# Low-rank row product of the composed matrix: column-tiled partial sums plus an adder matmul, with matching buffers, job order and semaphore bookkeeping

A Trainium2 kernel in raw Bass, reviewed for correctness before it was run.

## The reference

~~~python
import numpy as np
import jax
import jax.numpy as jnp
def _softmax(x, axis=-1):
    return jax.nn.softmax(x, axis=axis)
def _gelu(x):
    return jax.nn.gelu(x, approximate=True)
def _silu(x):
    return jax.nn.silu(x)
def _sigmoid(x):
    return jax.nn.sigmoid(x)
def _layernorm(x, axis=-1, eps=1e-05):
    m = jnp.mean(x, axis=axis, keepdims=True)
    v = jnp.var(x, axis=axis, keepdims=True)
    return (x - m) / jnp.sqrt(v + eps)
def _scatter_add(tgt, idx, src, axis=0):
    return tgt.at[idx].add(src)
def _segment_sum(src, seg, n):
    return jax.ops.segment_sum(src, seg, n)
kernel_name = 'mk_cond_resid_d4_seqx_r4_a14864'
def setup_inputs(seed: int=0):
    np.random.seed(seed)
    _w = jnp.asarray
    def _rec_inputs():
        import jax
        import jax.numpy as jnp
        _rk = jax.random.key(seed)
        x = -0.0003929 + 0.9999 * jax.random.normal(jax.random.fold_in(_rk, 1), (64, 64, 1024), jnp.float32)
        _lenS = 64 - jax.random.randint(jax.random.fold_in(_rk, 7), (64,), 0, max(1, 64 // 4) + 1, jnp.int32)
        _lenS2 = 64 - jax.random.randint(jax.random.fold_in(_rk, 8), (64,), 0, max(1, 64 // 4) + 1, jnp.int32)
        itok_B_8_3872 = jax.random.randint(jax.random.fold_in(_rk, 11), (64,), 8, 3873, jnp.int32)
        itok_B_0_7 = jax.random.randint(jax.random.fold_in(_rk, 12), (64,), 0, 8, jnp.int32)
        itok_B_0_2 = jax.random.randint(jax.random.fold_in(_rk, 13), (64,), 0, 3, jnp.int32)
        condB_codebook = -0.0625 + 0.715345 * jax.random.normal(jax.random.fold_in(_rk, 14), (64,), jnp.float32)
        return (x, itok_B_8_3872, itok_B_0_7, itok_B_0_2, condB_codebook)
    x, itok_B_8_3872, itok_B_0_7, itok_B_0_2, condB_codebook = _rec_inputs()
    def _L0_cond_setup():
        import math
        import jax, jax.numpy as jnp
        import numpy as np
        H, N, B, L = (64, 64, 16, 1024)
        DT_MIN, DT_MAX = (0.001, 0.1)
        def _get_kernel(log_dt, C, log_A_real, A_imag, length):
            Cc = C[..., 0] + 1j * C[..., 1]
            dt = jnp.exp(log_dt)
            A = -jnp.exp(log_A_real) + 1j * A_imag
            dtA = A * dt[:, None]
            P = dtA[:, :, None] * jnp.arange(length, dtype=jnp.float32)
            Cs = Cc * (jnp.exp(dtA) - 1.0) / A
            K = 2.0 * jnp.einsum('hn,hnl->hl', Cs, jnp.exp(P)).real
            return K
        key = jax.random.key(seed)
        ks = jax.random.split(key, 6)
        u = jax.random.normal(ks[0], (B, H, L), dtype=jnp.float32)
        length = jax.random.randint(ks[1], (B,), 0, L)
        log_dt = jax.random.uniform(ks[2], (H,), dtype=jnp.float32) * (math.log(DT_MAX) - math.log(DT_MIN)) + math.log(DT_MIN)
        C = jax.random.normal(ks[3], (H, N, 2), dtype=jnp.float32)
        log_A_real = jnp.log(0.5 * jnp.ones((H, N), dtype=jnp.float32))
        A_imag = math.pi * jnp.broadcast_to(jnp.arange(N, dtype=jnp.float32), (H, N))
        D = jax.random.normal(ks[4], (H,), dtype=jnp.float32)
        return {'u': u, 'length': length, 'log_dt': log_dt, 'C': C, 'log_A_real': log_A_real, 'A_imag': A_imag, 'D': D}
    _L0_cond_all = _L0_cond_setup()
    _L0_cond_in = {k: v for k, v in _L0_cond_all.items() if k in ('log_dt', 'C', 'log_A_real', 'A_imag', 'D')}
    del _L0_cond_all
    def _L1_cond_setup():
        import jax, jax.numpy as jnp
        import numpy as np
        TOP_K = 2
        LANG_BIAS = 5.0
        SCALING = 32.0 / 16.0
        LANGUAGE_PAD_ID = -1
        key = jax.random.key(seed)
        ks = jax.random.split(key, 6)
        B, T, D, O, E, R = (4, 512, 1024, 1024, 8, 16)
        x = jax.random.normal(ks[0], (B, T, D), dtype=jnp.float32)
        language_ids = jax.random.randint(ks[1], (B,), 0, E).astype(jnp.int64)
        W = jax.random.normal(ks[2], (O, D), dtype=jnp.float32) * (1.0 / np.sqrt(D))
        Wr = jax.random.normal(ks[3], (E, D), dtype=jnp.float32) * (1.0 / np.sqrt(D))
        A = jax.random.normal(ks[4], (E, R, D), dtype=jnp.float32) * (1.0 / np.sqrt(D))
        Bm = jax.random.normal(ks[5], (O, R), dtype=jnp.float32) * 0.0
        Bm = jnp.broadcast_to(Bm, (E, O, R)) + jax.random.normal(ks[5], (E, O, R), dtype=jnp.float32) * 0.02
        return {'x': x, 'language_ids': language_ids, 'W': W, 'Wr': Wr, 'A': A, 'B': Bm}
    _L1_cond_all = _L1_cond_setup()
    _L1_cond_in = {k: v for k, v in _L1_cond_all.items() if k in ('W', 'Wr', 'A', 'B')}
    del _L1_cond_all
    def _L2_cond_setup():
        import jax, jax.numpy as jnp
        import numpy as np
        B, S, D_IN, D_OUT = (4, 512, 1024, 1024)
        R, NUM_LABELERS = (32, 5)
        LORA_SCALING = 16 / 32
        key = jax.random.key(seed)
        k1, k2, k3, k4, k5 = jax.random.split(key, 5)
        x = jax.random.normal(k1, (B, S, D_IN), dtype=jnp.float32)
        labeler_index = jax.random.randint(k2, (B,), 0, NUM_LABELERS, dtype=jnp.int64)
        W = jax.random.normal(k3, (D_OUT, D_IN), dtype=jnp.float32) * 0.02
        lora_A = jax.random.normal(k4, (NUM_LABELERS, D_IN, R), dtype=jnp.float32) * 0.02
        lora_B_w = jax.random.normal(k5, (D_OUT, R), dtype=jnp.float32) * 0.02
        return {'x': x, 'labeler_index': labeler_index, 'W': W, 'lora_A': lora_A, 'lora_B_w': lora_B_w}
    _L2_cond_all = _L2_cond_setup()
    _L2_cond_in = {k: v for k, v in _L2_cond_all.items() if k in ('W', 'lora_A', 'lora_B_w')}
    del _L2_cond_all
    def _L3_cond_setup():
        import jax, jax.numpy as jnp
        import numpy as np
        GROUP = 128
        LORA_ALPHA = 32.0
        LORA_RANK = 64
        key = jax.random.key(seed)
        k1, k2, k3, k4 = jax.random.split(key, 4)
        O, I = (1024, 1024)
        x = jax.random.normal(k1, (4, 512, I), dtype=jnp.float32)
        weight = jax.random.normal(k2, (O, I), dtype=jnp.float32) * 0.02
        wg = weight.reshape(O, I // GROUP, GROUP)
        scale_log = jnp.log(jnp.clip(jnp.max(jnp.abs(wg), axis=2, keepdims=True), 1e-05))
        codebook = jnp.array([-1.0, -0.25, 0.0, 1.0], dtype=jnp.float32)
        lora_A = jax.random.normal(k3, (LORA_RANK, I), dtype=jnp.float32) * 0.02
        lora_B = jax.random.normal(k4, (O, LORA_RANK), dtype=jnp.float32) * 0.02
        return {'x': x, 'weight': weight, 'scale_log': scale_log, 'codebook': codebook, 'lora_A': lora_A, 'lora_B': lora_B}
    _L3_cond_all = _L3_cond_setup()
    _L3_cond_in = {k: v for k, v in _L3_cond_all.items() if k in ('weight', 'scale_log', 'lora_A', 'lora_B')}
    del _L3_cond_all
    return {'x': x, 'itok_B_8_3872': itok_B_8_3872, 'itok_B_0_7': itok_B_0_7, 'itok_B_0_2': itok_B_0_2, 'condB_codebook': condB_codebook, 'L0_cond_log_dt': _L0_cond_in['log_dt'], 'L0_cond_C': _L0_cond_in['C'], 'L0_cond_log_A_real': _L0_cond_in['log_A_real'], 'L0_cond_A_imag': _L0_cond_in['A_imag'], 'L0_cond_D': _L0_cond_in['D'], 'L1_cond_W': _L1_cond_in['W'], 'L1_cond_Wr': _L1_cond_in['Wr'], 'L1_cond_A': _L1_cond_in['A'], 'L1_cond_B': _L1_cond_in['B'], 'L2_cond_W': _L2_cond_in['W'], 'L2_cond_lora_A': _L2_cond_in['lora_A'], 'L2_cond_lora_B_w': _L2_cond_in['lora_B_w'], 'L3_cond_weight': _L3_cond_in['weight'], 'L3_cond_scale_log': _L3_cond_in['scale_log'], 'L3_cond_lora_A': _L3_cond_in['lora_A'], 'L3_cond_lora_B': _L3_cond_in['lora_B']}
def reference(x, itok_B_8_3872, itok_B_0_7, itok_B_0_2, condB_codebook, L0_cond_log_dt, L0_cond_C, L0_cond_log_A_real, L0_cond_A_imag, L0_cond_D, L1_cond_W, L1_cond_Wr, L1_cond_A, L1_cond_B, L2_cond_W, L2_cond_lora_A, L2_cond_lora_B_w, L3_cond_weight, L3_cond_scale_log, L3_cond_lora_A, L3_cond_lora_B):
    import jax
    import jax.numpy as jnp
    def _L0_cond_ref(u, length, log_dt, C, log_A_real, A_imag, D):
        import math
        import jax, jax.numpy as jnp
        import numpy as np
        H, N, B, L = (64, 64, 16, 1024)
        DT_MIN, DT_MAX = (0.001, 0.1)
        def _get_kernel(log_dt, C, log_A_real, A_imag, length):
            Cc = C[..., 0] + 1j * C[..., 1]
            dt = jnp.exp(log_dt)
            A = -jnp.exp(log_A_real) + 1j * A_imag
            dtA = A * dt[:, None]
            P = dtA[:, :, None] * jnp.arange(length, dtype=jnp.float32)
            Cs = Cc * (jnp.exp(dtA) - 1.0) / A
            K = 2.0 * jnp.einsum('hn,hnl->hl', Cs, jnp.exp(P)).real
            return K
        Bq, Hq, Lq = u.shape
        mask = (jnp.arange(Lq) < length[:, None]).astype(u.dtype)
        u_m = u * mask[:, None, :]
        kernel = _get_kernel(log_dt, C, log_A_real, A_imag, Lq)
        n = 2 * Lq
        k_f = jnp.fft.rfft(kernel, n=n)
        u_f = jnp.fft.rfft(u_m, n=n)
        y = jnp.fft.irfft(u_f * k_f, n=n)[..., :Lq]
        y = y + u_m * D[:, None]
        return y * mask[:, None, :]
    def _L1_cond_ref(x, language_ids, W, Wr, A, B):
        import jax, jax.numpy as jnp
        import numpy as np
        TOP_K = 2
        LANG_BIAS = 5.0
        SCALING = 32.0 / 16.0
        LANGUAGE_PAD_ID = -1
        base = jnp.einsum('btd,od->bto', x, W)
        E = Wr.shape[0]
        logits = jnp.einsum('btd,ed->bte', x.astype(jnp.float32), Wr.astype(jnp.float32))
        expert_targets = language_ids
        valid = expert_targets >= 0
        tgt = jnp.where(valid, expert_targets, 0)
        bias = jax.nn.one_hot(tgt, E, dtype=logits.dtype) * LANG_BIAS
        bias = jnp.where(valid[:, None], bias, 0.0)
        logits = logits + bias[:, None, :]
        topw, topi = jax.lax.top_k(logits, TOP_K)
        weights = jax.nn.softmax(topw, axis=-1)
        gates = jnp.sum(jax.nn.one_hot(topi, E, dtype=weights.dtype) * weights[..., None], axis=-2)
        gates = gates.astype(x.dtype)
        h = jnp.einsum('btd,erd->bter', x, A)
        lora_out = jnp.einsum('bter,bte,eor->bto', h, gates, B)
        return base + SCALING * lora_out
    def _L2_cond_ref(x, labeler_index, W, lora_A, lora_B_w):
        import jax, jax.numpy as jnp
        import numpy as np
        B, S, D_IN, D_OUT = (4, 512, 1024, 1024)
        R, NUM_LABELERS = (32, 5)
        LORA_SCALING = 16 / 32
        base = jnp.einsum('bsi,oi->bso', x, W)
        labelers_A = lora_A[labeler_index]
        low = jnp.einsum('bsi,bir->bsr', x, labelers_A)
        delta = jnp.einsum('bsr,or->bso', low, lora_B_w) * LORA_SCALING
        return base + delta
    def _L3_cond_ref(x, weight, scale_log, codebook, lora_A, lora_B):
        import jax, jax.numpy as jnp
        import numpy as np
        GROUP = 128
        LORA_ALPHA = 32.0
        LORA_RANK = 64
        O, I = weight.shape
        lora_delta = lora_B @ lora_A * (LORA_ALPHA / LORA_RANK)
        cb = codebook / jnp.clip(jnp.max(jnp.abs(codebook)), 1e-08)
        scale = jnp.exp(scale_log)
        wg = (weight + lora_delta).reshape(O, I // GROUP, GROUP)
        normalized = wg / scale
        thresholds = (cb[:-1] + cb[1:]) * 0.5
        idx = jnp.searchsorted(thresholds, normalized, side='left')
        quantized = cb[idx]
        w = jax.lax.stop_gradient(quantized - normalized) + normalized
        w_q = (w * scale).reshape(O, I)
        w_eff = w_q + lora_delta
        return x @ w_eff.T
    x = x + _L0_cond_ref(x, itok_B_8_3872, L0_cond_log_dt, L0_cond_C, L0_cond_log_A_real, L0_cond_A_imag, L0_cond_D)
    x = x + _L1_cond_ref(x, itok_B_0_7, L1_cond_W, L1_cond_Wr, L1_cond_A, L1_cond_B)
    x = x + _L2_cond_ref(x, itok_B_0_2, L2_cond_W, L2_cond_lora_A, L2_cond_lora_B_w)
    x = x + _L3_cond_ref(x, L3_cond_weight, L3_cond_scale_log, condB_codebook, L3_cond_lora_A, L3_cond_lora_B)
    return x
_drawn_inputs = setup_inputs
def setup_inputs(seed=0):
    import zlib
    import numpy as np
    out = dict(_drawn_inputs(seed))
    spreads = {'L0_cond_log_A_real': (-0.6931471824645996, 0.2)}
    factors = {}
    for name, (base, spread) in spreads.items():
        noise = np.random.default_rng([zlib.crc32(name.encode()), seed]).standard_normal(out[name].shape)
        drawn = base * np.exp(spread * noise) if base else spread * noise
        out[name] = jnp.asarray(drawn.astype(out[name].dtype))
    for name, factor in factors.items():
        out[name] = (out[name] * factor).astype(out[name].dtype)
    return out
~~~

## The kernel before

This version passed the check below.

Parts that the change does not touch are left out, as marked.

~~~python
from contextlib import ExitStack
import math
import concourse.bass as bass
from concourse import mybir
F32 = mybir.dt.float32
F32R = mybir.dt.float32r
I32 = mybir.dt.int32
U32 = mybir.dt.uint32
U8 = mybir.dt.uint8
ALU = mybir.AluOpType
ACT = mybir.ActivationFunctionType
AX_X = mybir.AxisListType.X
P = 128
BANK = 512
MAGIC = 12582912.0
LN2_HI, LN2_LO = 0.693145751953125, 1.42860682030941723e-6
TWO_PI = (6.28125, 0.0019350051879882812, 3.0199157663446e-07)
BIG = 3.0e38
def resid_stack_kernel(nc, x, lengths, languages, labels, codebook, log_dt, C_ri, log_A_real, A_imag, D_skip,
                       W1, Wr, A_lang, B_lang, W2, A_lab, B_lab, W3, scale_log, A3_lora, B3_lora, out):
    B, H, L = x.shape
    N = A_imag.shape[1]
    NC = L // P
    E, R, _ = A_lang.shape
    ER = E * R
    NL, _, RL = A_lab.shape
    LR = NL * RL
    R3 = A3_lora.shape[0]
    K_CODES = codebook.shape[0]
    HB = 2
    TILES = H // HB
    SPAN = 32
    LOWC = ER + E + LR
    C_H, C_LOG, C_LOW = L, L + ER, L + ER + E
    MW = L + LOWC
    EW = L + ER
    KP = 2 * P
    PARTS = P // SPAN
    MULT = SPAN + 2 * PARTS + 2
    assert (B, N, ER, LR, HB * B, L // SPAN) == (64, 64, 128, 160, P, SPAN)
    MT = EW // P
    kpad = nc.dram_tensor("kpad", [H, 2, KP], F32, kind="Internal").ap()
    cursor = [(nc.sbuf_base + 31) // 32 * 32]
    def place(name, shape, dt, at=None):
        off = cursor[0] if at is None else at
        size = 4 * math.prod(shape[1:])
        t = nc.alloc_sbuf_tensor_at(name, shape, dt, offset=off)
        cursor[0] = off + (size + 31) // 32 * 32
        return t
    QUARTERS = 4
    QO = L // QUARTERS
    QT_TILES = QO // P
    QCOLS = QT_TILES * L
    FIXED = 4
    ident = place("ident", [P, P], F32)
    iota = place("iota", [P, K_CODES], F32)
    mask = place("mask", [P, NC, B], I32)
    langbias = place("langbias", [P, E], F32)
    labsel = place("labsel", [P, NL], F32)
    region_m = cursor[0]
    Mh = place("Mh", [P, NC, MW], F32R)
    Ml = place("Ml", [P, NC, MW], F32R)
    R1h = place("R1h", [P, L], F32R)
    R1l = place("R1l", [P, L], F32R)
    R2s = place("R2s", [3 * RL, L], F32R)
    BLh = place("BLh", [P, LR], F32R)
    BLl = place("BLl", [P, LR], F32R)
    region_carry = cursor[0]
    QT = place("QT", [P, NC, EW], F32)
    region_lowrank = cursor[0]
    at_QT = region_lowrank - 4 * NC * EW
    LAp = place("LAp", [P, MT, LR], F32)
    AT = place("AT", [P, NC, ER + E], F32)
    after_lowrank = region_lowrank + 4 * (NC * QO + 2 * QO)
    assert cursor[0] <= after_lowrank
    cursor[0] = after_lowrank
    Bw3 = place("Bw3", [P, NC, 3 * RL], F32)
    A3 = [place("A3a", [P, NC, QO], F32)]
    region_q = cursor[0]
    vq = place("vq", [P, QT_TILES, L], F32)
    dq = [place(f"dq{n}", [P, QT_TILES, L], F32) for n in range(2)]
    step_t = place("step_t", [P, 2, 1024], F32)
    qq = [place(f"quant{q}", [P, QT_TILES, L], F32) for q in range(QUARTERS)]
    tau = place("tau", [P, K_CODES + 1], F32)
    cb = place("cb", [P, K_CODES], F32)
    steps = place("steps", [P, 2, K_CODES], F32)
    n_steps = place("n_steps", [1, 1], I32)
    tabs = place("tabs", [P, 4, H], F32)
    mrow = place("mrow", [P, MULT], F32)
    Drow = place("Drow", [1, H], F32)
    half_pi = place("half_pi", [P, 1], F32)
    fixed_tau = place("fixed_tau", [P, FIXED], F32)
    fixed_rise = place("fixed_rise", [P, FIXED], F32)
    scale3 = place("scale3", [P, NC, NC], F32)
    inv_scale3 = place("inv_scale3", [P, NC, NC], F32)
    assert cursor[0] <= nc.sbuf_usable_end, cursor[0]
    E1 = place("E1", [P, NC, EW], F32, at=region_m)
    A2 = place("A2", [P, NC, L], F32)
    LA = place("LA", [P, NC, NL, RL], F32)
# ... lines 100 to 103 left out
    assert cursor[0] <= region_carry, (cursor[0], region_carry)
    A3.append(place("A3b", [P, NC, QO], F32, at=region_lowrank))
    m32 = place("m32", [P, 2, QO], F32)
    assert cursor[0] <= after_lowrank
    over = [nc.alloc_sbuf_tensor_at(f"above{n}", [P, FIXED, QCOLS], U8, offset=at)
             for n, at in enumerate((region_q - 4 * NC * QO, region_q + 4 * (3 * QCOLS + 2 * 1024)))]
    scale8 = place("scale8", [NC, P * NC], F32, at=region_q + 4 * (4 * QCOLS + 2 * 1024))
    B3n = place("B3n", [P, NC, R3], F32, at=region_q + 4 * (5 * QCOLS + 2 * 1024))
    A3raw = place("A3raw", [R3, L], F32, at=region_q + 4 * (6 * QCOLS + 2 * 1024))
    HH = H // 2
    C_U, C_W, C_CHUNK = slice(SPAN, SPAN + PARTS), slice(SPAN + PARTS, SPAN + 2 * PARTS), SPAN + 2 * PARTS
# ... lines 115 to 127 left out
    toep = place("toep", [P, HB, 2, P], F32R, at=at_turns)
    Vt = place("Vt", [P, H, SPAN], F32, at=region_q - 4 * NC * QO)
    A_nat = place("A_nat", [P, L], F32, at=region_carry + 4 * 2 * EW)
    Wr_nat = place("Wr_nat", [E, L], F32)
    BwIn = place("BwIn", [P, NC, RL], F32)
    len_i = place("len_i", [P, B], I32)
    len_f = place("len_f", [P, B], F32)
# ... lines 135 to 153 left out
    CB = NC * B
    SB = CB - B
    at_quant2, at_quant3 = (region_q + 4 * (n * QCOLS + 2 * 1024) for n in (5, 6))
    X = place("X", [P, HB, HB * NC, SPAN], F32, at=at_quant2)
    XT = place("XT", [P, HB, HB * NC, SPAN], F32)
    assert cursor[0] <= at_quant3
    QB = place("QB", [P, HB, PARTS, SPAN], F32, at=at_quant3)
    QC = place("QC", [P, HB, PARTS, SPAN], F32)
# ... lines 162 to 168 left out
    ZZ = place("ZZ", [P, NC - 1, 2, B], F32, at=at_expo)
    SK = place("SK", [P, HB, SB], F32)
# ... lines 171 to 176 left out
    SL_ROWS = NC // HB
    Sl = Sl_strip[:, :, 0:SB // SL_ROWS]
    O = place("O", [P, L], F32, at=region_lowrank)
# ... lines 180 to 183 left out
    hgTl = place("hgTl", [P, P], F32R)
    lowm = place("lowm", [P, NL, RL], F32)
    low3 = place("low3", [P, 3, RL], F32)
    lowTs = place("lowTs", [3 * RL, P], F32R)
    assert cursor[0] <= region_lowrank + 4 * NC * QO, (cursor[0], region_lowrank)
    with ExitStack() as ctx:
        bank = [ctx.enter_context(nc.psum_tensor(f"bank{n}", [P, BANK], F32)) for n in range(8)]
        def sem(name):
            return ctx.enter_context(nc.semaphore(name))
# ... lines 193 to 197 left out
        kpad_stored = sem("kpad_stored")
        ident_ready, consts_ready, pool_step, bw_ready, e1_ready, a2_ready = (
            sem("ident_ready"), sem("consts_ready"), sem("pool_step"), sem("bw_ready"), sem("e1_ready"), sem("a2_ready"))
        dve_step, act_step, stage_full, stage_free = sem("dve_step"), sem("act_step"), sem("stage_full"), sem("stage_free")
        places_ready, sel_ready, early_done = sem("places_ready"), sem("sel_ready"), sem("early_done")
# ... lines 203 to 210 left out
        qt_full, qt_free, a3_ready = sem("qt_full"), sem("qt_free"), sem("a3_ready")
        m_full, m_taken, m_lo, lowrank_hi, lowrank_lo = sem("m_full"), sem("m_taken"), sem("m_lo"), sem("lowrank_hi"), sem("lowrank_lo")
        passed = {e: sem(f"waits_passed_{e}") for e in ("dve", "pool")}
        def hold(eng, name):
            eng.sem_inc(passed[name], 1)
        def deltas(q):
            return [("delta", q, n) for n in range(2 * QT_TILES)]
        order = [("w2t", 0, 0), ("w2t", 0, 1), ("scale",), ("qt0", 0), ("codesT",), ("qt0", 1), ("codes",), ("w2t", 1, 0), ("w2t", 1, 1)]
        order += [("qt", 1, 0), ("b3t", 0), ("b3t", 1), ("qt", 1, 1)] + deltas(0) + [("w2t", 2, 0), ("w2t", 2, 1), ("qt", 1, 2)]
        order += [("at", 0), ("at", 1), ("wrt",)]
        between = {2: deltas(1)[:2], 3: deltas(1)[2:], 5: [("nat4",)] + deltas(2)[:2], 6: deltas(2)[2:]}
        for kt in range(2, NC):
            order += [("qt", kt, 0), ("qt", kt, 1)]
            if kt == 2:
                order += [("qt", 0, 3), ("qt", 1, 3)]
            if kt + 1 < NC:
                order += [("w2t", kt + 1, 0), ("w2t", kt + 1, 1)]
            order += between.get(kt, []) + [("qt", kt, 2), ("qt", kt, 3)]
        order += deltas(3)[:2]
        for mt in range(MT):
            order += [("lap", mt)] + ([("a3", 0, mt)] if mt < 4 else [])
        order += deltas(3)[2:]
        for q in range(QUARTERS):
            for mt in range(MT + 1):
                order += [("m", q, mt)]
                if q + 1 < QUARTERS and mt in (3, 5, 7, 8):
                    order += [("a3", q + 1, (3, 5, 7, 8).index(mt))]
        jobs = [j for j in order if j[0] not in ("b3t", "qt0", "qt", "m")]
        jobno = {j: n for n, j in enumerate(jobs)}
        mno = {j: n for n, j in enumerate(j for j in order if j[0] == "m")}
        LAST_Q = QUARTERS - 1
        M_LAST = mno["m", LAST_Q, 0]
        KERN_IN = 6
        def m_bank(n):
            return bank[2 + n % 6 if n < M_LAST else 4 + n % 4]
        def m_before(n):
            return max([k + 1 for k in range(n) if m_bank(k) is m_bank(n)], default=0)
        def stage(j):
            return bank[jobno[j] % 2]
        def m_parts(q, mt):
            cols = slice(q * QO, (q + 1) * QO)
            if mt == MT:
                return slice(0, 3 * RL), R2s[:, cols], None
            if mt == NC:
                return slice(0, P), R1h[:, cols], R1l[:, cols]
            return slice(0, P), Mh[:, mt, cols], Ml[:, mt, cols]
        x_loaded, xt_loaded, out_stored = sem("x_loaded"), sem("xt_loaded"), sem("out_stored")
        toep_loaded = sem("toep_loaded")
        end_taken = sem("end_taken")
        X_LOADS = HB * P // SPAN
# ... lines 261 to 283 left out
        LAST = TILES - 1
        Q_STEPS = 3
        SCAN_STEPS = 12
        PARTS3 = ((0, 0), (0, 1), (1, 0))
        with nc.Block() as block:
            @block.sync
            def _(sp):
                def store(i):
# ... lines 292 to 305 left out
                def load_w3(q, t):
                    sp.dma_start(vq[:, t, :], W3[q * QO + t * P:q * QO + (t + 1) * P, :]).then_inc(ld_w3[t], 16)
                sp.dma_start(cb[:, :], bass.AP(codebook.tensor, 0, [[0, P], [1, K_CODES]])).then_inc(ld_codes, 16)
                sp.dma_start(scale8[:, :], scale_log.rearrange("(t p) g a -> t (p g a)", p=P)).then_inc(ld_scale, 16)
# ... lines 310 to 324 left out
                sp.dma_start(Wr_nat[:, :], Wr).then_inc(ld_rank, 16)
                sp.dma_start(BwIn[:, :, :], B_lab.rearrange("(t p) r -> p t r", p=P)).then_inc(ld_rank, 16)
                next_w2(3)
                sp.wait_ge(consts_ready, 1)
# ... lines 329 to 373 left out
            def _(pool):
# ... lines 375 to 425 left out
                def madd(out, a, scale, b):
                    w = out.shape[1]
                    step(pool.tensor_scalar(nx[:, 6, 0:w], a, scale, None, ALU.mult))
                    step(pool.tensor_tensor(out, nx[:, 6, 0:w], b, ALU.add))
                def e1_diagonal(it):
                    pool.wait_ge(ld_w1[it], 16)
                    d = E1[:, it, it * P:(it + 1) * P]
                    pool.tensor_tensor(d, d, ident[:, :], ALU.add).then_inc(e1_ready, 1)
                def a2_diagonal(it):
                    pool.wait_ge(stage_free, jobno[("w2t", it, it // 4)] + 1)
                    d = A2[:, it, it * P:(it + 1) * P]
                    pool.tensor_tensor(d, d, ident[:, :], ALU.add).then_inc(a2_ready, 1)
                t = [nx[:, n, :] for n in range(6)]
                def poly(n):
                    step(pool.tensor_scalar(t[5], t[5], 1.0 / math.factorial(n), None, ALU.add))
                    step(pool.tensor_tensor(t[5], t[5], t[4], ALU.mult))
                e1_diagonal(0)
# ... lines 443 to 448 left out
                step(pool.tensor_scalar(t[1], t[0], 1.0 / math.log(2.0), MAGIC, ALU.mult, ALU.add))
                step(pool.tensor_scalar(t[2], t[1], MAGIC, None, ALU.subtract))
                e1_diagonal(2)
                pool.wait_ge(e1_ready, 3)
# ... lines 453 to 455 left out
                pool.wait_ge(e1_ready, 4)
                step(pool.tensor_scalar(t[5], t[4], 1.0 / math.factorial(7), None, ALU.mult))
                poly(6)
                e1_diagonal(4)
# ... lines 460 to 468 left out
                poly(1)
                step(pool.tensor_scalar(t[5], t[5], 1.0, None, ALU.add))
                e1_diagonal(7)
                pool.wait_ge(e1_ready, 8)
                step(pool.tensor_scalar(nx_bits[:, :], t[2], 127.0, float(1 << 23), ALU.add, ALU.mult))
                step(pool.tensor_tensor(exps[:, :], t[5], nx_bits[:, :].bitcast(F32), ALU.mult))
                dt, dtA_re, dtA_im, rem_n, turn_n = exps[:, 0:1], nat[:, 1, :], nat[:, 2, :], nat[:, 3, :], nat[:, 7, :]
                step(pool.tensor_scalar(dtA_re, exps[:, 1:1 + N], dt, -1.0, ALU.mult, ALU.mult))
                step(pool.tensor_scalar(dtA_im, nat[:, 0, :], dt, None, ALU.mult))
                step(pool.tensor_scalar(turn_n, dtA_im, 1.0 / (2 * math.pi), MAGIC, ALU.mult, ALU.add))
                step(pool.tensor_scalar(turn_n, turn_n, MAGIC, None, ALU.subtract))
                madd(rem_n, turn_n, -TWO_PI[0], dtA_im)
                madd(rem_n, turn_n, -TWO_PI[1], rem_n)
                step(pool.tensor_scalar(turn_n, turn_n, -TWO_PI[2], None, ALU.mult))
                pool.tensor_tensor(rem_n, rem_n, turn_n, ALU.add).then_inc(nat_rem, 1)
                pool.wait_ge(nat_rem, 1)
                a2_diagonal(1)
                a2_diagonal(2)
                pool.wait_ge(ld_blang, 16 * NC)
                pool.tensor_scalar(E1[:, :, L:EW], E1[:, :, L:EW], 2.0, None, ALU.mult).then_inc(e1_ready, 1)
                pool.wait_ge(ld_rank, 48)
                for n in range(3):
                    pool.tensor_scalar(Bw3[:, :, n * RL:(n + 1) * RL], BwIn[:, :, :], 0.5, None, ALU.mult).then_inc(bw_ready, 1)
                for it in range(3, NC):
                    a2_diagonal(it)
                for j in order:
                    name, *which = j
                    if j == ("lap", MT - 1):
                        pool.wait_ge(lowrank_hi, 3)
                        pool.tensor_tensor(Ml[:, :, C_H:C_LOW], AT[:, :, :], Mh[:, :, C_H:C_LOW].bitcast(F32), ALU.subtract).then_inc(lowrank_lo, 1)
                        pool.tensor_tensor(Ml[:, :, C_LOW:MW], LAp[:, 0:NC, :], Mh[:, :, C_LOW:MW].bitcast(F32), ALU.subtract).then_inc(lowrank_lo, 1)
                        pool.tensor_tensor(BLl[:, :], LAp[:, NC, :], BLh[:, :].bitcast(F32), ALU.subtract).then_inc(lowrank_lo, 1)
                    elif name == "a3" and which[0] == which[1]:
                        q = which[0]
                        pool.wait_ge(stage_free, jobno[j] + 1)
                        for t in range(QT_TILES):
                            d = A3[q % 2][:, q * QT_TILES + t, t * P:(t + 1) * P]
                            pool.tensor_tensor(d, d, ident[:, :], ALU.add).then_inc(a3_ready, 1)
                    elif name == "m":
                        q, mt = which
                        n = mno[j]
                        pool.wait_ge(m_taken, n + 1)
                        rows, hi, lo = m_parts(q, mt)
                        if mt == MT:
                            rows = slice(2 * RL, 3 * RL)
                            lo = hi = hi[2 * RL:3 * RL, :]
                            pool.wait_ge(m_lo, n)
                            pool.wait_ge(a3_ready, QT_TILES * min(q + 2, QUARTERS))
                        pool.tensor_tensor(lo, m32[rows, n % 2, :], hi.bitcast(F32), ALU.subtract).then_inc(m_lo, 1)
                        if mt == MT:
                            pool.wait_ge(m_lo, n + 1)
                        if j == ("m", LAST_Q, 2):
                            pool.wait_ge(cols_ready, 1)
                            expand_b(0, first=True)
                            pool.wait_ge(qb_step, Q_STEPS)
                        elif j == ("m", LAST_Q, 4):
                            pool.wait_ge(tab_out, 1)
                            expand_c(None, Q_STEPS)
                            pool.wait_ge(qc_step, Q_STEPS)
                        elif j == ("m", LAST_Q, 5):
                            expand_b(1)
                            pool.wait_ge(qb_step, 2 * Q_STEPS)
                        elif j == ("m", LAST_Q, 6):
                            c_lo(0)
# ... lines 533 to 540 left out
                for i in (LAST - 2, LAST - 1):
                    expand_c(i + 1, Q_STEPS * TILES)
                    c_lo(i + 1)
            @block.tensor
            def _(pe):
                def state_transpose(i, first=False):
# ... lines 547 to 549 left out
                    for hh in range(HB):
                        last = pe.transpose(psZ[0][:, hh * P:(hh + 1) * P], QB[:, hh, :, :].rearrange("p k r -> p (k r)"), ident[:, :])
                    last.then_inc(bT_done, 1)
                def chunk_states(i, hh, first=False):
# ... lines 554 to 571 left out
                def from_states(i, hh):
                    if hh == 0:
                        pe.wait_ge(cl_done, i + 1)
                        pe.wait_ge(sl_done, i + 1)
                    rows = slice(hh * SL_ROWS, (hh + 1) * SL_ROWS)
                    for n, (w, p) in enumerate(PARTS3):
                        states = Sl[:, rows, :] if p else Sh[:, hh, :].rearrange("p (k n) -> p k n", k=SL_ROWS)
                        last = pe.matmul(psY[hh][:, B:CB].rearrange("p (k n) -> p k n", k=SL_ROWS), (Ch, Cl)[w][:, hh, :], states,
                                         start=False, stop=(n == 2), skip_group_check=True)
# ... lines 581 to 595 left out
                def gated_transpose(i):
                    pe.wait_ge(hg_done, i + 1)
                    pe.transpose(psT[:, 0:P], hg[:, :, :].rearrange("p e r -> p (e r)"), ident[:, :]).then_inc(hgT_ready, 1)
                def low_gated(i):
                    pe.wait_ge(hgTl_done, i + 1)
# ... lines 601 to 603 left out
                def low_transpose(i):
                    pe.wait_ge(low3_done, i + 1)
                    pe.transpose(psT[0:3 * RL, P:2 * P], low3[:, :, :].rearrange("p n r -> p (n r)"), ident[:, :]).then_inc(lowT_ready, 1)
                def gated_out(i):
                    for a, b in ((hgTh, R1h), (hgTh, R1l), (hgTl, R1h)):
# ... lines 609 to 693 left out
                def nat4_t():
                    pe.wait_ge(nat4_ready, 1)
                    several(("nat4",), 4, lambda ps, n: pe.transpose(ps[:, n * H:(n + 1) * H], nat4[:, n, :], ident[0:H, 0:H]))
                def at(g):
                    if g == 0:
                        pe.wait_ge(ld_rank, 48)
                    several(("at", g), 4, lambda ps, n: pe.transpose(
                        ps[:, n * P:(n + 1) * P], A_nat[:, (4 * g + n) * P:(4 * g + n + 1) * P], ident[:, :]))
                def wrt():
                    several(("wrt",), NC, lambda ps, c: pe.transpose(ps[:, c * E:(c + 1) * E], Wr_nat[:, c * P:(c + 1) * P], ident[0:E, 0:E]))
                def qt0(part):
                    if part == 0:
# ... lines 706 to 740 left out
                def a3(q, n):
                    if n == 0:
                        pe.wait_ge(quant_done, q + 1)
                    several(("a3", q, n), 2 * QT_TILES, lambda ps, m: pe.transpose(
                        ps[:, m * P:(m + 1) * P], qq[q][:, m % QT_TILES, (2 * n + m // QT_TILES) * P:(2 * n + m // QT_TILES + 1) * P], ident[:, :]))
                def kern(part):
                    if part == 0:
                        pe.wait_ge(cols_ready, 2)
                        pe.wait_ge(tab_out, 1)
                        pe.wait_ge(m_taken, M_LAST)
                    for g in range(part * H // 16, (part + 1) * H // 16):
                        heads = slice(4 * g, 4 * g + 4)
                        last = pe.matmul(bank[2][:, 16 * g:16 * (g + 1)].rearrange("p (h k) -> p h k", k=PARTS),
                                         Vt[:, heads, :].rearrange("p h r -> p (h r)"), X1T[:, heads, 0:PARTS], start=True, stop=True)
                    if part == 3:
                        last.then_inc(kern_full, 1)
                def kern_transpose():
                    pe.wait_ge(kf_ready, 1)
                    for k in range(PARTS):
                        last = pe.transpose(bank[3][0:H, k * SPAN:(k + 1) * SPAN], Kt[:, k, :], ident[0:SPAN, 0:SPAN])
                    last.then_inc(kernT_full, 1)
                def m(q, mt):
                    n = mno[("m", q, mt)]
                    if mt == 0:
                        pe.wait_ge(stage_free, jobno[("a3", q, 3)] + 1)
                        pe.wait_ge(a3_ready, QT_TILES * (q + 1))
                        if q == 0:
                            pe.wait_ge(qt_free, NC)
                            pe.wait_ge(bw_ready, 3)
                    if m_before(n):
                        pe.wait_ge(m_taken, m_before(n))
                    rows = 3 * RL if mt == MT else P
                    for kt in range(NC):
                        lhs = Bw3[:, kt, :] if mt == MT else QT[:, kt, mt * P:(mt + 1) * P]
                        if (q, mt) == (LAST_Q, KERN_IN) and kt < 4:
                            kern(kt)
                        last = pe.matmul(m_bank(n)[0:rows, 0:QO], lhs, A3[q % 2][:, kt, :], start=(kt == 0), stop=(kt == NC - 1))
                    last.then_inc(m_full, 1)
                do = dict(scale=scale_t, b3t=b3t, delta=delta, w2t=w2t, codesT=codes_t, codes=codes, nat4=nat4_t, at=at, wrt=wrt, qt0=qt0, qt=qt, lap=lap,
                          a3=a3, m=m)
                for j in order:
                    name, *which = j
                    do[name](*which)
                    if j == ("m", LAST_Q, 4):
                        state_transpose(0, first=True)
                    elif j == ("m", LAST_Q, 5):
                        for hh in range(HB):
                            chunk_states(0, hh, first=True)
                    elif j == ("m", LAST_Q, 6):
                        kern_transpose()
                        state_transpose(1)
                    elif j == ("m", LAST_Q, 8):
                        for hh in range(HB):
                            within(0, hh, first=True)
                        for hh in range(HB):
                            from_states(0, hh)
                for hh in range(HB):
                    chunk_states(1, hh)
                for hh in range(HB):
                    within(1, hh)
                pe.wait_ge(m_lo, len(mno))
                tile(0, True, True, True, first=True)
                with pe.Fori(1, LAST - 2) as i:
# ... lines 804 to 806 left out
                last_tile(LAST)
            @block.scalar
            def _(act):
                def x_hi(i, hh, first=False):
                    act.wait_ge(xq_done, HB * i + hh + 1)
                    if not first:
                        act.wait_ge(t0_done, HB * (i - 1) + hh + 1)
                    cols = slice(hh * B, (hh + 1) * B)
                    act.activation(xh[:, :, cols], xq[:, :, cols], ACT.Copy).then_inc(xh_done, 1)
                def b_hi(i, first=False):
# ... lines 817 to 846 left out
                def x0_hi(i, hh):
                    act.wait_ge(x0_done, HB * i + hh + 1)
                    cols = slice(hh * B, (hh + 1) * B)
                    act.activation(x0h[:, :, cols], xT[:, :, cols], ACT.Copy).then_inc(x0h_done, 1)
                def gate_exp(i):
# ... lines 852 to 856 left out
                def low_hi(i):
                    act.wait_ge(lowT_ready, i + 1)
                    act.activation(lowTs[:, :], psT[0:3 * RL, P:2 * P], ACT.Copy).then_inc(lowTh_done, 1)
                def take_out(i, first=False):
                    act.wait_ge(out_full, i + 1)
# ... lines 862 to 944 left out
                for j in order:
# ... lines 946 to 948 left out
                    elif name == "b3t":
# ... lines 950 to 952 left out
                        if g == 1:
                            act.wait_ge(ld_a3, 16)
                            for rows in (slice(0, R3), slice(R3, 2 * R3)):
                                act.activation(A3hh[rows, :], A3raw[:, :], ACT.Copy).then_inc(b3_hi, 1)
                    elif name == "delta":
# ... lines 958 to 984 left out
                    elif name == "qt0" or (name == "qt" and which[1] == 2):
                        kt = 0 if name == "qt0" else which[0]
                        if j == ("qt0", 0):
                            continue
                        if kt == 2:
                            act.wait_ge(bw_ready, 3)
                            act.wait_ge(kpad_stored, 16)
                            act.wait_ge(early_done, 1)
                        s = 2 + 3 * (kt % 2)
                        act.wait_ge(qt_main, kt + 1)
                        act.activation(QT[:, kt, 0:BANK], bank[s][:, :], ACT.Copy)
                        act.activation(QT[:, kt, BANK:L], bank[s + 1][:, :], ACT.Copy).then_inc(qt_taken, 1)
                    elif name == "qt":
                        kt, part = which
                        if part < 2:
                            continue
                        act.wait_ge(qt_full, kt + 1)
                        act.activation(QT[:, kt, L:EW], bank[4 + 3 * (kt % 2)][:, 0:ER], ACT.Copy).then_inc(qt_free, 1)
                        if kt == 2:
                            nat_sine()
# ... lines 1005 to 1008 left out
                            compare(1, 1)
                    elif name == "lap":
                        mt = which[0]
                        take(j, LAp[:, mt, :], stage(j)[:, 0:LR])
                        if 4 <= mt < 4 + FIXED:
                            compare(2, mt - 4)
                        if mt == MT - 1:
                            act.wait_ge(stage_free, jobno[j] + 1)
                            act.activation(Mh[:, :, C_H:C_LOW], AT[:, :, :], ACT.Copy).then_inc(lowrank_hi, 1)
                            act.activation(Mh[:, :, C_LOW:MW], LAp[:, 0:NC, :], ACT.Copy).then_inc(lowrank_hi, 1)
                            act.activation(BLh[:, :], LAp[:, NC, :], ACT.Copy).then_inc(lowrank_hi, 1)
                    elif name == "a3":
                        q, n = which
                        if (q, n) == (0, 0):
                            act.wait_ge(quant_done, 2)
                        take(j, A3[q % 2][:, 2 * n:2 * n + 2, :], stage(j)[:, :].rearrange("p (t o) -> p t o", t=2))
                        if (q, n) == (LAST_Q, 3):
                            sines(1)
                    else:
                        q, mt = which
                        n = mno[j]
                        rows, hi, _ = m_parts(q, mt)
                        act.wait_ge(m_full, n + 1)
                        act.activation(hi, m_bank(n)[rows, 0:QO], ACT.Copy)
                        if n == 0:
                            act.wait_ge(lowrank_lo, 3)
                        if n >= 2:
                            act.wait_ge(m_lo, n - 1)
                        act.activation(m32[rows, n % 2, :], m_bank(n)[rows, 0:QO], ACT.Copy).then_inc(m_taken, 1)
                        if q == 0 and 4 <= mt < 4 + FIXED:
                            compare(3, mt - 4)
                        if j == ("m", 2, 4):
                            sines(0)
                        elif j == ("m", 2, 6):
                            exponentials()
                        elif j == ("m", LAST_Q, 2):
                            state_columns()
                        elif j == ("m", LAST_Q, 3):
                            for hh in range(HB):
                                x_hi(0, hh, first=True)
                            kernel_rows()
                        elif j == ("m", LAST_Q, 4):
                            b_hi(0, first=True)
                        elif j == ("m", LAST_Q, 5):
                            states_in(0, first=True)
                            act.wait_ge(kern_full, 1)
                            for a in range(4):
                                rows = slice(a * SPAN, (a + 1) * SPAN)
                                act.activation(Kt[:, :, a::4], bank[2][rows, 0:4 * H].rearrange("p (g h k) -> p h k g", h=4, k=PARTS)[:, a, :, :],
                                               ACT.Copy).then_inc(kern_taken, 1)
# ... lines 1059 to 1070 left out
                states_in(1)
                act.sem_inc(out_taken, 1)
                tile(0, True, True, True, first=True)
                tile(1, True, True, True, second=True)
# ... lines 1075 to 1085 left out
                act.dma_start(bass.AP(out.tensor, (HB * LAST + 1) * L + BANK, [[H * L, B], [1, BANK]]), O[B:2 * B, BANK:L]).then_inc(out_stored, 16)
            @block.vector
            def _(dve):
                def turn_q(i, hh, first=False):
# ... lines 1090 to 1104 left out
                def x_lo(i, hh):
                    dve.wait_ge(xh_done, HB * i + hh + 1)
                    cols = slice(hh * B, (hh + 1) * B)
                    dve.tensor_tensor(xl[:, :, cols], xq[:, :, cols], xh[:, :, cols].bitcast(F32), ALU.subtract).then_inc(xl_done, 1)
                def b_lo(i):
# ... lines 1110 to 1112 left out
                ODD, BEFORE_ODD, EVEN, BEFORE_EVEN = slice(1, 7, 2), slice(0, 6, 2), slice(2, 7, 2), slice(1, 6, 2)
                LEVELS = ((0, ODD, BEFORE_ODD), (1, slice(3, 4), slice(1, 2)), (1, slice(5, 6), slice(3, 4)), (0, EVEN, BEFORE_EVEN))
# ... lines 1115 to 1144 left out
                GATE_STEPS, GATE_EARLY = 10, 4
# ... lines 1146 to 1176 left out
                def low_select(i):
                    dve.wait_ge(low_done, i + 1)
                    dve.tensor_tensor(lowm[:, :, :], psL[:, ER + E:LOWC].rearrange("p (l r) -> p l r", l=NL),
                                      labsel[:, :].unsqueeze(2).broadcast_to([P, NL, RL]), ALU.mult).then_inc(gate_low, 1)
                    dve.wait_ge(gate_low, 2 * i + 1)
                    dve.tensor_reduce(low3[:, 0, :], lowm[:, :, :].rearrange("p l r -> p r l"), AX_X, ALU.add).then_inc(gate_low, 1)
                    dve.wait_ge(gate_low, 2 * i + 2)
                    dve.tensor_copy(low3[:, 1:3, :], low3[:, 0:1, :].broadcast_to([P, 2, RL])).then_inc(low3_done, 1)
                def low_lo(i):
                    dve.wait_ge(lowTh_done, i + 1)
                    part = lowTs[RL:2 * RL, :]
                    dve.tensor_tensor(part, psT[RL:2 * RL, P:2 * P], part.bitcast(F32), ALU.subtract).then_inc(lowTl_done, 1)
                def tile(i, next1, next2):
                    if next2:
# ... lines 1191 to 1282 left out
                n_all = a[:, K_CODES - 1:K_CODES]
                dve.tensor_scalar(places, places, 1.0, None, ALU.subtract).then_inc(places_ready, 1)
                dve.wait_ge(stage_free, jobno[("scale",)] + 1)
                flat = scale3[:, :, :].rearrange("p t g -> p (t g)")
# ... lines 1287 to 1293 left out
                step(dve.tensor_scalar(langbias[:, :], iota[:, 0:E], ids_f[:, 0:1], 5.0, ALU.is_equal, ALU.mult))
                dve.tensor_scalar(labsel[:, :], iota[:, 0:NL], ids_f[:, 1:2], None, ALU.is_equal).then_inc(early_done, 1)
                dve.wait_ge(stage_free, jobno[("codesT",)] + 1)
                dve.wait_ge(consts_ready, 1)
                dve.tensor_scalar(sel[:, :], iota[0:K_CODES, :], codesT[:, 0, 0:1], None, ALU.is_equal).then_inc(sel_ready, 1)
                dve.wait_ge(stage_free, jobno[("codes",)] + 1)
                kept_tau, kept_code = steps[:, 0, :], steps[:, 1, :]
# ... lines 1301 to 1315 left out
                CH = step_t.shape[2]
                n_ch = QCOLS // CH
                BITS = K_CODES.bit_length() - 1
# ... lines 1319 to 1443 left out
                def read(mt):
                    dve.wait_ge(m_full, mno["m", LAST_Q, mt] + 1)
                read(0)
                for hh in range(HB):
# ... lines 1448 to 1493 left out
_INS = ["x", "itok_B_8_3872", "itok_B_0_7", "itok_B_0_2", "condB_codebook", "L0_cond_log_dt", "L0_cond_C",
# ... lines 1495 to 1497 left out
def kernel(**inputs):
# ... lines 1499 to 1503 left out
    for name in _INS:
        a = np.ascontiguousarray(inputs[name])
        arrays[f"in_{name}"] = a
        args.append(nc.dram_tensor(f"in_{name}", a.shape, mybir.dt.from_np(a.dtype), kind="ExternalInput").ap())
    shape = inputs["x"].shape
    args.append(nc.dram_tensor("out_x", shape, F32, kind="ExternalOutput").ap())
# ... lines 1510 to 1513 left out
~~~

## The change

The 96-row product that fills `R2s` used eight full fp32 matmuls per quarter against a threefold copy of the scaled `B_lab`. The new version keeps a single 32-column copy, `Bw`, and spreads the eight K-tiles over the four 32-partition column groups of one PSUM bank so that they can run side by side. ScalarE copies the four partial sums to `Bw_parts`. One matmul with the 0/1 matrix `adder` then adds them and replicates the result three times. The extra step becomes job `("m", q, BW)`, placed before the last ordinary tile so that its evacuation overlaps PE work.

~~~diff
--- before.py
+++ after.py
@@ -73,9 +73,11 @@
     AT = place("AT", [P, NC, ER + E], F32)
     after_lowrank = region_lowrank + 4 * (NC * QO + 2 * QO)
     assert cursor[0] <= after_lowrank
     cursor[0] = after_lowrank
-    Bw3 = place("Bw3", [P, NC, 3 * RL], F32)
+    Bw = place("Bw", [P, NC, RL], F32)
+    Bw_parts = place("Bw_parts", [P, QO], F32)
+    adder = place("adder", [P, 3 * RL], F32)
     A3 = [place("A3a", [P, NC, QO], F32)]
     region_q = cursor[0]
     vq = place("vq", [P, QT_TILES, L], F32)
     dq = [place(f"dq{n}", [P, QT_TILES, L], F32) for n in range(2)]
@@ -229,10 +231,12 @@
         order += deltas(3)[:2]
         for mt in range(MT):
             order += [("lap", mt)] + ([("a3", 0, mt)] if mt < 4 else [])
         order += deltas(3)[2:]
+        BW = MT + 1
         for q in range(QUARTERS):
             for mt in range(MT + 1):
+                order += [("m", q, BW)] if mt == MT - 1 else []
                 order += [("m", q, mt)]
                 if q + 1 < QUARTERS and mt in (3, 5, 7, 8):
                     order += [("a3", q + 1, (3, 5, 7, 8).index(mt))]
         jobs = [j for j in order if j[0] not in ("b3t", "qt0", "qt", "m")]
@@ -486,10 +490,15 @@
                 a2_diagonal(2)
                 pool.wait_ge(ld_blang, 16 * NC)
                 pool.tensor_scalar(E1[:, :, L:EW], E1[:, :, L:EW], 2.0, None, ALU.mult).then_inc(e1_ready, 1)
                 pool.wait_ge(ld_rank, 48)
-                for n in range(3):
-                    pool.tensor_scalar(Bw3[:, :, n * RL:(n + 1) * RL], BwIn[:, :, :], 0.5, None, ALU.mult).then_inc(bw_ready, 1)
+                pool.tensor_scalar(Bw[:, :, :], BwIn[:, :, :], 0.5, None, ALU.mult).then_inc(bw_ready, 1)
+                block = [slice(n * RL, (n + 1) * RL) for n in range(P // RL)]
+                step(pool.tensor_tensor(adder[:, block[0]], ident[:, block[0]], ident[:, block[1]], ALU.add))
+                step(pool.tensor_tensor(adder[:, block[1]], ident[:, block[2]], ident[:, block[3]], ALU.add))
+                step(pool.tensor_tensor(adder[:, block[2]], adder[:, block[0]], adder[:, block[1]], ALU.add))
+                for n in range(2):
+                    pool.tensor_scalar(adder[:, block[n]], adder[:, block[2]], 1.0, None, ALU.mult).then_inc(bw_ready, 1)
                 for it in range(3, NC):
                     a2_diagonal(it)
                 for j in order:
                     name, *which = j
@@ -507,8 +516,11 @@
                     elif name == "m":
                         q, mt = which
                         n = mno[j]
                         pool.wait_ge(m_taken, n + 1)
+                        if mt == BW:
+                            pool.sem_inc(m_lo, 1)
+                            continue
                         rows, hi, lo = m_parts(q, mt)
                         if mt == MT:
                             rows = slice(2 * RL, 3 * RL)
                             lo = hi = hi[2 * RL:3 * RL, :]
@@ -768,14 +780,23 @@
                             pe.wait_ge(qt_free, NC)
                             pe.wait_ge(bw_ready, 3)
                     if m_before(n):
                         pe.wait_ge(m_taken, m_before(n))
-                    rows = 3 * RL if mt == MT else P
+                    if mt == BW:
+                        for kt in range(NC):
+                            rows = slice(kt % 4 * RL, (kt % 4 + 1) * RL)
+                            last = pe.matmul(m_bank(n)[rows, 0:QO], Bw[:, kt, :], A3[q % 2][:, kt, :], start=(kt < 4), stop=(kt >= 4))
+                        last.then_inc(m_full, 1)
+                        return
+                    if mt == MT:
+                        pe.wait_ge(m_taken, mno["m", q, BW] + 1)
+                        pe.matmul(m_bank(n)[0:3 * RL, 0:QO], adder[:, :], Bw_parts[:, :], start=True, stop=True).then_inc(m_full, 1)
+                        return
                     for kt in range(NC):
-                        lhs = Bw3[:, kt, :] if mt == MT else QT[:, kt, mt * P:(mt + 1) * P]
+                        lhs = QT[:, kt, mt * P:(mt + 1) * P]
                         if (q, mt) == (LAST_Q, KERN_IN) and kt < 4:
                             kern(kt)
-                        last = pe.matmul(m_bank(n)[0:rows, 0:QO], lhs, A3[q % 2][:, kt, :], start=(kt == 0), stop=(kt == NC - 1))
+                        last = pe.matmul(m_bank(n)[:, 0:QO], lhs, A3[q % 2][:, kt, :], start=(kt == 0), stop=(kt == NC - 1))
                     last.then_inc(m_full, 1)
                 do = dict(scale=scale_t, b3t=b3t, delta=delta, w2t=w2t, codesT=codes_t, codes=codes, nat4=nat4_t, at=at, wrt=wrt, qt0=qt0, qt=qt, lap=lap,
                           a3=a3, m=m)
                 for j in order:
@@ -1026,10 +1047,13 @@
                             sines(1)
                     else:
                         q, mt = which
                         n = mno[j]
+                        act.wait_ge(m_full, n + 1)
+                        if mt == BW:
+                            act.activation(Bw_parts[:, :], m_bank(n)[:, 0:QO], ACT.Copy).then_inc(m_taken, 1)
+                            continue
                         rows, hi, _ = m_parts(q, mt)
-                        act.wait_ge(m_full, n + 1)
                         act.activation(hi, m_bank(n)[rows, 0:QO], ACT.Copy)
                         if n == 0:
                             act.wait_ge(lowrank_lo, 3)
                         if n >= 2:
~~~

## The check

The check is the build for the chip, then a run in the instruction-level simulator with its race detector on. The run must end, and the outputs must be finite and agree with the reference within bounds. The ways it can end:

A. it passes
B. a data race: two accesses to the same memory (SBUF, PSUM or DRAM) that nothing orders, a PSUM bank conflict among them
C. a semaphore race: a wait that different increments can meet, or an increment or clear that is not ordered with a wait and can change what the wait sees
D. deadlock or hang: instructions wait on each other for ever, whether the build finds the cycle, the simulator stops, or the run times out
E. NaN or inf turns up in an output or on the way
F. wrong values: finite, but they differ from the reference by more than the check allows
G. a read of memory that was never written or still holds another tile's data, or an access out of bounds
H. the build refuses the kernel: no space, an operand or instruction that the hardware rules do not allow, or a check of the builder such as low-precision accumulation
I. the chip stops the program with an error

## The review, before the run

**Layout.** `Bw3` took 3072 bytes per partition. `Bw`, `Bw_parts` and `adder` take 1024 + 1024 + 384 = 2432, a multiple of 32. `A3a` and everything relative to `region_q` move down together, so the visible `region_q - 4 * NC * QO` overlays still coincide with `A3a`. Safe as far as shown.

**Adder values.** Blocks 0 and 1 hold `ident` blocks 0+1 and 2+3, and block 2 is their sum. Blocks 0 and 1 are then overwritten with block 2. The result is 1 where p % 32 == r, in three identical copies, and each dependent Pool op is behind a `step`. Safe.

**`bw_ready`.** One increment for `Bw` plus two for `adder` gives 3, and PE and ScalarE still wait for 3. `BwIn` has been read by then, before QT covers it. Safe.

**PSUM groups.** kt 0..3 start in quadrants 0..3 and kt 4..7 accumulate in the same quadrants. The Trainium skill's PSUM page says a start clears bits per bank and written quadrant, so the four open groups do not disturb each other. The operands are plain F32 with output starts 0/32/64/96 and 32 columns each. The remaining risk is a rule about partition 96 or about several open groups, since no `skip_group_check` is given.

**Numbering and banks.** Each quarter now has 11 jobs, 44 in all, and `M_LAST` is 33. The last quarter uses banks 5,6,7,4,5,6,7,4, then 5 (BW), 6, 7. It stays within banks 4..7, and `m_before` adapts. `kern` waits for `m_taken` 33, so banks 2 and 3 are free.

**`Bw_parts`.** PE reads it after `pe.wait_ge(m_taken, mno["m", q, BW] + 1)`. ScalarE rewrites it only after the next quarter's BW `m_full`, which PE raises after that read. Safe.

**`m_full`, `m_taken`.** Each gets one increment per job, from PE and ScalarE respectively, in order. The triggers that the ScalarE `continue` skips never match mt = 10. No wait cycle was found.

**`m_lo`: least trusted.** The total is right, because BW adds one through `pool.sem_inc(m_lo, 1)`. Every other increment comes from a Pool `tensor_tensor` on completion. The `sem_inc` is a sequencer operation. The Trainium skill's PSUM page warns that such an increment waits only for earlier instructions to be dispatched, not to complete.

In quarter 0, mt 7 has n = 7, BW has n = 8 and mt 8 has n = 9. Pool issues the subtraction for n = 7, which reads `m32[:, 1]`. It then passes `pool.wait_ge(m_taken, 9)` and increments `m_lo`. Nothing makes Pool wait for the n = 7 subtraction first. ScalarE's BW branch has no `m_lo` wait either. The newest one in ScalarE's history, at n = 7, is for 6, which covers subtractions 0..5 only.

ScalarE at n = 9 executes `act.wait_ge(m_lo, n - 1)`, that is 8, and then rewrites `m32[:, 1]`. The value 8 should mean subtractions 0..7. It can also be reached by subtractions 0..6 plus the BW increment. So two different sets of increments meet one wait, and the reuse of `m32` slot 1 is not ordered after its reader. The same pattern recurs in each quarter: n = 20, 31 and 42 wait for 19, 30 and 41.

In real timing the mt 8 matmuls probably leave time for the subtraction, so values would likely be right. The ordering still is not established. The existing MT branch brackets its Pool op with `pool.wait_ge(m_lo, n)` and `pool.wait_ge(m_lo, n + 1)`; the BW branch has no such wait before its increment.

Later waits are unambiguous. MT on ScalarE asks for n_b + 1 (n_b being BW's index), and the mt 8 subtraction follows both earlier increments. MT on Pool and PE's `len(mno)` wait need every increment issued so far.

**Numerics.** Multiplying by ones and reassociating eight fp32 sums is harmless, and the three copies are identical.

Chances: A 0.26, B 0.10, C 0.51, D 0.02, E 0.01, F 0.03, G 0.01, H 0.05, I 0.01.

Forecast: C

## The result

The version failed with a semaphore race.

~~~text
SemaphoreRace: Activation (I-3348) waits for semaphore $169 m_lo >= 8, which can be met by Pool (I-1224) (incremented it to 7), Pool (I-1226) (incremented it to 8) and also by Pool (I-1224) (incremented it to 7), Pool (I-1228) (incremented it to 9): on hardware the wait may pass after either.
~~~

## The repair

A later version passed the same check. Against the failing version:

~~~diff
--- before.py
+++ after.py
@@ -512,18 +512,19 @@
                         pool.wait_ge(stage_free, jobno[j] + 1)
                         for t in range(QT_TILES):
                             d = A3[q % 2][:, q * QT_TILES + t, t * P:(t + 1) * P]
                             pool.tensor_tensor(d, d, ident[:, :], ALU.add).then_inc(a3_ready, 1)
                     elif name == "m":
                         q, mt = which
                         n = mno[j]
                         pool.wait_ge(m_taken, n + 1)
                         if mt == BW:
+                            pool.wait_ge(m_lo, n)
                             pool.sem_inc(m_lo, 1)
                             continue
                         rows, hi, lo = m_parts(q, mt)
                         if mt == MT:
                             rows = slice(2 * RL, 3 * RL)
                             lo = hi = hi[2 * RL:3 * RL, :]
                             pool.wait_ge(m_lo, n)
                             pool.wait_ge(a3_ready, QT_TILES * min(q + 2, QUARTERS))
                         pool.tensor_tensor(lo, m32[rows, n % 2, :], hi.bitcast(F32), ALU.subtract).then_inc(m_lo, 1)
~~~

## Why

**The fault.** It lies in the new Pool branch for job `("m", q, BW)`: `if mt == BW: pool.sem_inc(m_lo, 1)`. It comes after `pool.wait_ge(m_taken, n + 1)` and nothing else. Every other `m_lo` increment among the printed lines rides on a Pool `tensor_tensor` through `.then_inc(m_lo, 1)`, so it fires when that subtraction completes. The bare `sem_inc` is not tied to the completion of any subtraction. The Trainium skill's PSUM page says that semaphore operations run on the sequencer, which waits only until earlier engine instructions are dispatched.

**The numbers.** `EW` is 1024 + 128 = 1152, so `MT` is 9 and `BW` is 10. The line `order += [("m", q, BW)] if mt == MT - 1 else []` puts the new job before mt 8. In quarter 0 the jobs are therefore mt 0..7 as n = 0..7, BW as n = 8, mt 8 as n = 9 and mt 9 as n = 10.

**The order of events.**
- At n = 7 ScalarE waits for `m_lo` >= 6, writes `m32[:, 1]` and raises `m_taken` to 8. Subtractions 0..5 are then known to be complete.
- Pool issues subtraction 7, which reads `m32[:, 1]`.
- ScalarE's BW branch copies the bank into `Bw_parts`, raises `m_taken` to 9 and continues without any `m_lo` wait.
- Pool passes `m_taken` >= 9 and executes the `sem_inc`. Subtractions 6 and 7 may both still be running.
- At n = 9 ScalarE executes `act.wait_ge(m_lo, n - 1)`, which is 8, and then rewrites `m32[:, 1]`.

Beyond the six certain increments, the wait needs two more. They can be subtractions 6 and 7, or subtraction 6 and the `sem_inc`. Only the first pair proves that the reader of slot 1 has finished.

The message says the same: `I-1224` reaches 7, `I-1226` reaches 8 and `I-1228` reaches 9. By these counts they are subtraction 6, subtraction 7 and the BW increment. `I-3348` is ScalarE's wait at n = 9, the only printed wait on `m_lo` for 8.

**The repair.** The diff is one line, `pool.wait_ge(m_lo, n)`, ahead of the `sem_inc`. Each earlier job contributes exactly one increment, so at n = 8 the wait asks for all eight subtractions 0..7. The `sem_inc` can then only take the count from 8 to 9, and it can no longer help anyone reach 8.

In the later quarters BW is n = 19, 30 and 41, and the same count holds. The new wait cannot block for ever, because Pool has already issued all n increments it asks for.

This is a cure and does more than quiet the checker. After it, `m_lo` >= 8 implies that subtraction 7 has completed, so the rewrite of `m32` slot 1 is ordered after its reader. The repaired version passed the whole check.

**Not settled.** The tool reported one wait. The same pattern at n = 20, 31 and 42 follows from the code as far as it is printed (Pool lines for the last quarter's late jobs are left out), but no message for it is printed. No run shows `m32` actually overwritten early. Identifying the instruction numbers rests on their semaphore values, since some lines are left out.

## On a chip

It could do harm on a chip: ScalarE may overwrite `m32` slot 1 while Pool is still subtracting from it, which would put wrong low parts into `Ml` without any error. That a sequencer increment can fire before earlier engine work completes rests on the skill's PSUM page, and the reuse of the slot rests on the code; no run shows wrong values.

## The review in hindsight

The review forecast C and found the exact wait. The deciding step was to separate the kinds of increment ("Every other increment comes from a Pool `tensor_tensor` on completion. The `sem_inc` is a sequencer operation") and then to count: 8 "can also be reached by subtractions 0..6 plus the BW increment". That is the pair of sets in the message. It also saw that ScalarE's BW branch has no `m_lo` wait, so its knowledge stops at 6, and that the MT branch already has the missing wait.

One aside is weak: "the mt 8 matmuls probably leave time for the subtraction". For n = 9 the bank was last used by n = 3, so `m_before` asks only for `m_taken` 4 and PE may run ahead of ScalarE. Where it does, any margin comes from ScalarE's own work between the two writes of slot 1. This did not affect the forecast.

## What to carry to other kernels

When a new step joins a counted semaphore only to keep the numbering, check what kind of increment it makes. A bare `sem_inc` from the sequencer does not show that earlier work on that engine has completed, so put a wait for the previous count before it. Then, for each waiter, list which sets of increments could reach its value given what that waiter already knows, remembering that a branch which skips its usual wait leaves it knowing less.
